# Recommender scoring: token and table embedding sums, three-layer MLP, sigmoid

A Trainium2 kernel in Tile, and a series of changes to it. Each change is traced through the code, then its result is given.

`Program` records every instruction with its on-chip regions, derives the semaphore waits from overlaps in recorded order, and emits everything inside one `tile_critical`. The main loop spends 11 steps on each tile of 128 rows. Pool gathers word rows in pairs and VectorE adds them in PSUM, while row fetches on the sync and scalar queues supply up to two of a tile's 32 token columns. The small tables are looked up as one-hot count matmuls against three-term bf16 copies of the tables, and the sums land in a ring of feature tiles `g`. Each feature tile is transposed into `x_ring`, and a paced MLP generator runs over blocks of tiles, using `ps_h` banks that go back to a free list once they have been read.

## The inputs

The reference program's inputs, by name, type and shape:

~~~text
r_token_idx: int32 [16384, 32]
r_mh1_idx: int32 [16384, 20]
r_mh2_idx: int32 [16384, 20]
r_mh3_idx: int32 [16384, 20]
r_oh1_idx: int32 [16384]
r_oh2_idx: int32 [16384]
r_oh3_idx: int32 [16384]
r_oh4_idx: int32 [16384]
L0_rec_word_emb: float32 [50000, 300]
L0_rec_emb_mh1: float32 [1000, 64]
L0_rec_emb_mh2: float32 [5000, 64]
L0_rec_emb_mh3: float32 [10000, 64]
L0_rec_emb_oh1: float32 [100, 64]
L0_rec_emb_oh2: float32 [50, 64]
L0_rec_emb_oh3: float32 [20, 64]
L0_rec_emb_oh4: float32 [1000, 64]
L0_rec_wide_mh1: float32 [1000, 1]
L0_rec_wide_mh2: float32 [5000, 1]
L0_rec_wide_mh3: float32 [10000, 1]
L0_rec_wide_oh1: float32 [100, 1]
L0_rec_wide_oh2: float32 [50, 1]
L0_rec_wide_oh3: float32 [20, 1]
L0_rec_wide_oh4: float32 [1000, 1]
L0_rec_W1: float32 [748, 1024]
L0_rec_b1: float32 [1024]
L0_rec_W2: float32 [1024, 512]
L0_rec_b2: float32 [512]
L0_rec_W3: float32 [512, 256]
L0_rec_b3: float32 [256]
L0_rec_Wd: float32 [256, 1]
L0_rec_bd: float32 [1]
~~~

## The kernel

This version passes the check below.

~~~python
from contextlib import ExitStack
from copy import replace
import concourse.bass as bass
import concourse.tile as tile
from concourse import mybir
from concourse.masks import make_identity
from concourse._compat import with_exitstack
F32 = mybir.dt.float32
BF16 = mybir.dt.bfloat16
FP8 = mybir.dt.float8e3
I32 = mybir.dt.int32
U32 = mybir.dt.uint32
U16 = mybir.dt.uint16
U8 = mybir.dt.uint8
SIZES = {F32: 4, I32: 4, U32: 4, BF16: 2, U16: 2, FP8: 1, U8: 1}
AF = mybir.ActivationFunctionType
ALU = mybir.AluOpType
AX = mybir.AxisListType
P = 128
N_TOK, TOK_D = 32, 300
N_MH, EMB = 20, 64
ROW = EMB + 1
D1, D2, D3 = 1024, 512, 256
TOK_GROUP = 2
TOK_LAG = 3
TOK_BUFS = 6
HOT_BUFS = 2
FETCH_FROM = 2
FETCH_STEPS = 14.25
FETCH_MARGIN = 3.0
FETCH_BUFS = 2
COLUMN_AHEAD = 4
COLUMN_LAG = 1
LOADS = 32
LANES = 8
ROW_SEMAPHORES = 8
SCALAR_FROM = 5
SCALAR_BEFORE, SCALAR_AFTER = 3.5, 2
SCALAR_RATE = SCALAR_BEFORE + SCALAR_AFTER
SCALAR_MARGIN = 5.0
SCALAR_LOADS = 16
ROW_BYTES = 4 * TOK_D
WAKE = 27
EARLY = 3
BLOCK = 256
LAYER_TILES = 3
TWOS, ONES = 12, 8
SLOTS = 2 * LAYER_TILES
FRONT_STEPS = 24
FRONT_PACE = 2.0
TILE_STEPS = 10.4
TILE_STEPS_SUMS = 8.5
TILE_STEPS_LAST = 9.0
STORE_LAG = 2
HALF = P // 2
UPPER = 256.0
COUNT = 64.0
N_SMALL = 3 * N_MH + 4
ONEHOT = 6
SPLIT = 7
PART = 3 * SPLIT
STEPS = -(-HALF // ONEHOT)
TABLE_PACE = 1.5
LAYER_TIME = 2.5
SMALL = ("e1", "o4", "e2", "e3", "o1", "o2", "o3")
WIDE_IN_FRONT = ("mh1", "mh3", "oh2", "oh4")
COLUMN = {f: k * ROW for k, f in enumerate(("e1", "e2", "e3", "o1", "o2", "o3", "o4"))}
TOK_AT = 7 * ROW
WIDE_AT = COLUMN["o4"]
G_COLS = TOK_AT + TOK_D
IDX_MH = N_TOK
IDX_COLS = N_TOK + N_SMALL
class Instruction:
    __slots__ = ("emit", "sequencer", "stream", "tick", "waits", "known", "signals", "value", "batch")
    def __init__(self, emit, sequencer, stream):
        self.emit, self.sequencer, self.stream = emit, sequencer, stream
        self.signals = False
        self.batch = [self]
    def knows(self, stream):
        return self.tick if stream == self.stream else self.known.get(stream, 0)
class Queue:
    def __init__(self, program, name, engine):
        self.program, self.name, self.engine = program, name, engine
    def __getattr__(self, method):
        def record(*args, **operands):
            aps = [x for x in args if isinstance(x, bass.AP)]
            named = {k: x for k, x in operands.items() if isinstance(x, bass.AP)}
            outs = [named.pop("out")] if "out" in named else [aps.pop(0)]
            call = getattr(self.engine, method)
            return self.program.record(
                lambda: call(*args, **operands), self.name, self.name, aps + list(named.values()), outs
            )
        return record
class Program:
    def __init__(self, tc):
        self.tc, self.nc = tc, tc.nc
        self.engines = {
            "PE": self.nc.tensor,
            "DVE": self.nc.vector,
            "ACT": self.nc.scalar,
            "POOL": self.nc.gpsimd,
            "SP": self.nc.sync,
        }
        self.tensor, self.vector, self.scalar, self.gpsimd = (
            Queue(self, name, self.engines[name]) for name in ("PE", "DVE", "ACT", "POOL")
        )
        self.streams, self.in_order, self.ticks, self.members = {}, [], [], []
        for name in ("PE", "DVE", "ACT", "POOL", "SPq", "ACTq"):
            self.stream(name, True)
        self.known = {name: {} for name in self.engines}
        self.accesses, self.program = {}, []
        self.lanes = 0
        self.taken = {}
    def stream(self, name, in_order=False):
        if name not in self.streams:
            self.streams[name] = len(self.in_order)
            self.in_order.append(in_order)
            self.ticks.append(0)
            self.members.append([])
        return self.streams[name]
    @staticmethod
    def region(ap):
        size = SIZES[ap.dtype]
        pitch = size_of(ap.tensor)
        at = int(ap.offset) * size
        p0, b0 = divmod(at, pitch)
        dims = [(int(step), int(n)) for step, n in ap.ap]
        span = sum((n - 1) * abs(step) for step, n in dims[1:])
        return p0, p0 + dims[0][1], b0, b0 + (span + 1) * size
    def record(self, emit, sequencer, stream, reads, writes, clear=(), batch=None):
        ins = Instruction(emit, sequencer, self.stream(stream))
        if batch is not None:
            batch.append(ins)
            ins.batch = batch
        needed = {}
        def need(other):
            other = other.batch[-1]
            if other.batch is ins.batch:
                return
            if other.stream == ins.stream and stream == "PE":
                return
            best = needed.get(other.stream)
            if best is None or best.tick < other.tick:
                needed[other.stream] = other
        regions = [(self.region(ap), ap.tensor.name, False) for ap in reads if on_chip(ap)]
        regions += [(self.region(ap), ap.tensor.name, True) for ap in writes if on_chip(ap)]
        for (p0, p1, b0, b1), name, write in regions:
            for (q0, q1, c0, c1, wrote, _), other in self.accesses.get(name, {}).items():
                if (write or wrote) and p0 < q1 and q0 < p1 and b0 < c1 and c0 < b1:
                    need(other)
            if name in self.taken and not write and sequencer != "PE":
                banks, bank = self.taken.pop(name)
                banks.free.append(bank)
        for other in clear:
            need(other)
        known = self.known[sequencer]
        waits = [o for s, o in needed.items() if known.get(s, 0) < o.tick]
        waits = [
            o
            for o in waits
            if not any(d is not o and d.knows(o.stream) >= o.tick for d in waits)
        ]
        if waits:
            known = dict(known)
            for o in waits:
                for s, tick in o.known.items():
                    if known.get(s, 0) < tick:
                        known[s] = tick
                known[o.stream] = max(known.get(o.stream, 0), o.tick)
                o.signals = True
            self.known[sequencer] = known
        ins.waits = waits
        self.ticks[ins.stream] += 1
        ins.tick = self.ticks[ins.stream]
        ins.known = known
        self.members[ins.stream].append(ins)
        for region, name, write in regions:
            p0, p1, b0, b1 = region
            held = self.accesses.setdefault(name, {})
            if write:
                for key in [
                    k for k in held if p0 <= k[0] and k[1] <= p1 and b0 <= k[2] and k[3] <= b1
                ]:
                    if held[key] is not ins:
                        del held[key]
        for region, name, write in regions:
            self.accesses[name][(*region, write, ins.stream)] = ins
        self.program.append(ins)
        return ins
    def dma(self, queue, lane=None, **operands):
        name = "SP" if queue is self.nc.sync else "ACT"
        clear = ()
        if lane is None:
            lane = f"lane{self.lanes % LANES}"
            self.lanes += 1
            before = self.members[self.stream(lane)]
            clear = before[-1:]
        out, in_ = operands["out"], operands["in_"]
        return self.record(lambda: queue.dma_start(**operands), name, lane, [in_], [out], clear)
    def row(self, queue, lane, out, value, table, batch):
        name = "SP" if queue is self.nc.sync else "ACT"
        def emit():
            source = table[:, bass.ds(value(), ROW_BYTES)]
            def whole(ap):
                return [replace(a, ant_dge_precooked=True) for a in queue.lower_ap_dma(ap)]
            return queue.add_instruction(
                mybir.InstDMACopy(
                    name=self.nc.get_next_instruction_name(),
                    engine=queue.engine,
                    mode="Copy",
                    ins=whole(source),
                    outs=whole(out),
                    ant_dge_precooked=True,
                    queue=f"q{name if name == 'SP' else 'Act'}DynamicHW",
                )
            )
        return self.record(emit, name, lane, [], [out], batch=batch)
    def gather(self, lane, out, table, index, batch, buffer):
        def emit():
            return self.nc.gpsimd.indirect_dma_start(
                out=out,
                out_offset=None,
                in_=table,
                in_offset=bass.IndirectOffsetOnAxis(ap=index, axis=0),
            )
        return self.record(emit, "POOL", lane, [index], [out if batch else buffer], batch=batch)
    def load(self, queue, offsets, limit):
        name = "SP" if queue is self.nc.sync else "ACT"
        engine = mybir.EngineType.SP if name == "SP" else mybir.EngineType.Activation
        values = []
        def emit():
            loads, found = self.nc.values_load_multi_w_load_instructions(
                offsets,
                engines=[engine],
                min_val=0,
                max_val=limit,
                skip_runtime_bounds_check_because="the indices are rows of the table",
            )
            values.extend(found)
            return loads
        self.record(emit, name, name + "q", [offsets], [])
        return values
    def emit(self, last):
        semaphores = {}
        counts = [0] * len(self.in_order)
        def semaphore(s):
            if s not in semaphores:
                name = next(n for n, k in self.streams.items() if k == s)
                semaphores[s] = self.tc.alloc_semaphore(f"sem_{name}")
            return semaphores[s]
        for s, ordered in enumerate(self.in_order):
            if any(not ordered or i.signals for i in self.members[s]):
                semaphore(s)
        def wait(engine, waits):
            for k in range(0, len(waits), 2):
                ins = engine.wait_ge(semaphore(waits[k].stream), waits[k].value)
                for o in waits[k + 1 : k + 2]:
                    ins.wait_op(semaphore(o.stream), o.value, "sem-ge")
        with self.tc.tile_critical():
            for ins in self.program:
                engine, waits = self.engines[ins.sequencer], ins.waits
                load = self.in_order[ins.stream] and ins.stream >= self.streams["SPq"]
                on_it = [] if load else waits[:1]
                wait(engine, waits[len(on_it) :])
                made = ins.emit()
                if load:
                    made = made[-1]
                for o in on_it:
                    made.wait_op(semaphore(o.stream), o.value, "sem-ge")
                s = ins.stream
                if not self.in_order[s]:
                    counts[s] += 16
                    made.then_inc(semaphore(s), 16)
                elif ins.signals:
                    counts[s] += 1
                    made.then_inc(semaphore(s), 1)
                ins.value = counts[s]
                assert counts[s] < 32768
            wait(self.engines["SP"], last)
def size_of(tensor):
    n = 1
    for d in list(tensor.shape)[1:]:
        n *= int(d)
    return n * SIZES[tensor.dtype]
def on_chip(ap):
    return ap.space in (bass.MemoryType.SB, bass.MemoryType.PSUM)
class Banks:
    def __init__(self, program, pool, shape, name, bufs):
        self.program = program
        self.free = [
            pool.tile(shape, F32, name=f"{name}{k}", tag=f"{name}{k}") for k in range(bufs)
        ]
    def next(self):
        if not self.free:
            self.flush()
        bank = self.free.pop(0)
        self.program.taken[bank.tensor.name] = (self, bank)
        return bank
class Ring:
    def __init__(self, pool, shape, dtype, name, bufs):
        self.all = [
            pool.tile(shape, dtype, name=f"{name}{k}", tag=f"{name}{k}") for k in range(bufs)
        ]
        self.used = 0
    def next(self):
        self.used += 1
        return self.all[(self.used - 1) % len(self.all)]
    @property
    def slot(self):
        return (self.used - 1) % len(self.all)
@with_exitstack
def kernel_body(
    ctx: ExitStack,
    tc: tile.TileContext,
    idx: bass.AP,
    word: bass.AP,
    mh1: bass.AP,
    mh2: bass.AP,
    mh3: bass.AP,
    oh1: bass.AP,
    oh2: bass.AP,
    oh3: bass.AP,
    oh4: bass.AP,
    w1: bass.AP,
    b1: bass.AP,
    w2: bass.AP,
    b2: bass.AP,
    w3: bass.AP,
    b3: bass.AP,
    wd: bass.AP,
    bd: bass.AP,
    out: bass.AP,
):
    nc = tc.nc
    B = out.shape[0]
    NSUB, N = BLOCK // P, LAYER_TILES * P
    M1, M2, M3 = D1 // P, D2 // P, D3 // P
    NK = 6
    tables = {"e1": mh1, "o4": oh4, "e2": mh2, "e3": mh3, "o1": oh1, "o2": oh2, "o3": oh3}
    slices, n_h = {}, 0
    for f in SMALL:
        n = -(-tables[f].shape[0] // P)
        slices[f] = (n_h, n_h + n)
        n_h += n
    program = Program(tc)
    core, nc = nc, program
    pool = ctx.enter_context(tc.tile_pool(name="sbuf", bufs=1))
    psum = ctx.enter_context(tc.tile_pool(name="psum", bufs=1, space=bass.MemoryType.PSUM))
    def tile_of(shape, dtype, name):
        return pool.tile(shape, dtype, name=name, tag=name)
    tokp = Ring(pool, [P, TOK_GROUP * TOK_D], F32, "tok_rows", TOK_BUFS)
    idxp = Ring(pool, [P, NSUB, N_TOK], I32, "it", 4)
    ix_tile = tile_of([P, 2, N_SMALL], I32, "ix")
    low_tile = tile_of([P, max(2 * N_SMALL, n_h)], I32, "low")
    keys_tile = tile_of([P, max(4 * N_SMALL, n_h)], BF16, "keys")
    scp = Ring(pool, [P, P, 2, 2], BF16, "sc", 2)
    ohp = Ring(pool, [P, 2 * ONEHOT, n_h], BF16, "hot", HOT_BUFS)
    cp = Ring(pool, [P, n_h, HALF], U16, "cnt", 2)
    fp = Ring(pool, [P, TOK_D], F32, "fetched", FETCH_BUFS)
    fa = Ring(pool, [P, TOK_D], F32, "fetched_scalar", FETCH_BUFS)
    gp = Ring(pool, [P, G_COLS], F32, "g", 3)
    wp = Ring(pool, [P, 1], F32, "wide", 2)
    x_ring = tile_of([P, SLOTS, NK, P], F32, "x")
    shared = {
        "even": tile_of([P, max(M2 * N, PART * ROW)], F32, "even"),
        "odd": tile_of([P, max(M1 * N, PART * ROW)], F32, "odd"),
    }
    ps_h = Banks(program, psum, [P, 512], "ph", 2)
    ps_c = Banks(program, psum, [P, 2, 512], "pc", 2)
    pg_tile = psum.tile([P, 512], F32, name="pg", tag="pg")
    own = psum.tile([P, 512], F32, name="own", tag="own")
    chunk_rows = [
        [(0, 300, 428)],
        [(0, 428, 556)],
        [(0, 556, 684)],
        [(1, 684, 748), (1 + EMB, 0, TOK_D - 2 * P)],
        [(0, TOK_D - 2 * P, TOK_D - P)],
        [(0, TOK_D - P, TOK_D)],
    ]
    chunk_k = [max(at + b - a for at, a, b in rows) for rows in chunk_rows]
    chunk_at = [1, 1 + 2 * ROW, 1 + 4 * ROW, WIDE_AT, G_COLS - 2 * P, G_COLS - P]
    N_EARLY = 3
    def sync_dma(**operands):
        return program.dma(core.sync, **operands)
    ident = tile_of([P, P], F32, "ident")
    make_identity(nc, ident)
    ident_bf = tile_of([P, P], BF16, "ident_bf")
    nc.vector.tensor_copy(ident_bf, ident)
    scale = tile_of([P, NK], F32, "scale")
    nc.vector.memset(scale, 1.0)
    nc.vector.memset(scale[:, 0:1], 1.0 / N_MH)
    nc.vector.memset(scale[0:EMB, 1:2], 1.0 / N_MH)
    nc.vector.memset(scale[:, 4:6], 1.0 / N_TOK)
    nc.vector.tensor_reduce(scale[:, 3:4], ident[:, 0 : 1 + EMB], AX.X, ALU.add)
    nc.vector.tensor_scalar(
        scale[:, 3:4], scale[:, 3:4], 1.0 - 1.0 / N_TOK, 1.0 / N_TOK, op0=ALU.mult, op1=ALU.add
    )
    tok_sum = own[:, 128 : 128 + TOK_D]
    iota_i = low_tile[:, 0:n_h]
    nc.gpsimd.iota(iota_i, pattern=[[1, n_h]], base=0, channel_multiplier=0)
    iota_s = keys_tile[:, 0:n_h]
    nc.vector.tensor_copy(iota_s, iota_i)
    nc.vector.tensor_copy(own[:, 0 : n_h // 2], iota_s.bitcast(F32))
    iota = own[:, 0 : n_h // 2].bitcast(BF16)
    first = tile_of([P, 1, N_SMALL], I32, "first")
    lookups = [("e1", N_MH), ("e2", N_MH), ("e3", N_MH), ("o1", 1), ("o2", 1), ("o3", 1), ("o4", 1)]
    at = 0
    for f, n in lookups:
        nc.vector.memset(first[:, :, at : at + n], slices[f][0])
        at += n
    terms = tile_of([P, n_h, 3 * ROW], BF16, "terms")
    early_use = fa.all[-1]
    minus_count = early_use[:, 0 : P // 2].bitcast(BF16)
    nc.vector.tensor_single_scalar(minus_count, ident, -1.0 / COUNT, op=ALU.mult)
    zeros = early_use[:, P // 2 : P // 2 + ROW]
    nc.vector.memset(zeros, 0.0)
    def load_tables(part0, tag):
        raw = shared[tag][:, 0 : PART * ROW].rearrange("p (h d) -> p h d", d=ROW)
        for f in SMALL:
            table, (h0, h1) = tables[f], slices[f]
            full, rest = divmod(table.shape[0], P)
            a, b = max(h0, part0), min(h0 + full, part0 + PART)
            if a < b:
                sync_dma(
                    out=raw[:, a - part0 : b - part0, :],
                    in_=table[(a - h0) * P : (b - h0) * P, :].rearrange("(h p) d -> p h d", p=P),
                )
            if rest and part0 <= h0 + full < part0 + PART:
                sync_dma(out=raw[rest:P, h0 + full - part0, :], in_=zeros[rest:P, :])
                sync_dma(out=raw[0:rest, h0 + full - part0, :], in_=table[full * P :, :])
        return raw
    def convert_tables():
        tags = ("even", "odd")
        parts = range(0, n_h, PART)
        raws = [load_tables(parts[k], tags[k]) for k in range(2)]
        yield
        pieces = []
        for k, part0 in enumerate(parts):
            for at in range(part0, min(part0 + PART, n_h), SPLIT):
                pieces.append((k, at, min(at + SPLIT, part0 + PART, n_h)))
        def term(p, c):
            _, a, b = pieces[p]
            return terms[:, a:b, c * ROW : (c + 1) * ROW]
        def rows(p):
            k, a, b = pieces[p]
            return raws[k][:, a - parts[k] : b - parts[k], :]
        def make(p, c):
            if c == 0:
                nc.scalar.activation(term(p, 0), rows(p), AF.Copy, scale=COUNT)
                return
            _, a, b = pieces[p]
            left = ps_h.next()[:, 0 : (b - a) * ROW].rearrange("p (h d) -> p h d", d=ROW)
            nc.tensor.matmul(left, ident, rows(p), start=True, stop=False)
            for k in range(c):
                nc.tensor.matmul(left, minus_count, term(p, k), start=False, stop=(k == c - 1))
            nc.scalar.activation(term(p, c), left, AF.Copy, scale=COUNT)
        for step in range(len(pieces) + 2):
            for c in (2, 1, 0):
                if 0 <= step - c < len(pieces):
                    make(step - c, c)
            k, _, b = pieces[min(max(step - 2, 0), len(pieces) - 1)]
            if step >= 2 and b in parts and k + 2 < len(parts):
                raws.append(load_tables(parts[k + 2], tags[k % 2]))
            yield 1
    w1_sb = tile_of([P, NK, D1], F32, "w1_sb")
    w2_sb = tile_of([P, M1, D2], F32, "w2_sb")
    w3_sb = tile_of([P, M2, D3], F32, "w3_sb")
    wd_sb = tile_of([P, M3], F32, "wd_sb")
    b1_sb = tile_of([P, M1], F32, "b1_sb")
    b2_sb = tile_of([P, M2], F32, "b2_sb")
    b3_sb = tile_of([P, M3], F32, "b3_sb")
    bd_sb = tile_of([1, 1], F32, "bd_sb")
    def load_weights():
        nc.vector.memset(w1_sb[0:1, 3, :], 0.0)
        for k, rows in enumerate(chunk_rows):
            for at, a, b in rows:
                sync_dma(out=w1_sb[at : at + b - a, k, :], in_=w1[a:b, :])
        sync_dma(out=w2_sb, in_=w2.rearrange("(k p) m -> p k m", p=P))
        sync_dma(out=w3_sb, in_=w3.rearrange("(k p) m -> p k m", p=P))
        for sb, dram in ((wd_sb, wd), (b1_sb, b1), (b2_sb, b2), (b3_sb, b3), (bd_sb, bd)):
            sync_dma(out=sb, in_=dram)
    g_of = {}
    def features(t):
        if t not in g_of:
            g_of[t] = gp.next()
        return g_of[t]
    tiles_all = B // P
    n_groups = N_TOK // TOK_GROUP
    n_all = B // P * n_groups + TOK_LAG
    summed = set()
    token_indices = {}
    def add_up(t, q, rows):
        a, b = rows
        if q == 0:
            nc.vector.tensor_add(tok_sum, a, b)
        else:
            nc.vector.tensor_add(tok_sum, tok_sum, a)
            to = tok_sum
            if q == n_groups - 1:
                to = features(t)[:, TOK_AT:G_COLS]
                summed.add(t)
            nc.vector.tensor_add(to, tok_sum, b)
    def tokens():
        under_way = []
        for n in range(n_all):
            if n < n_all - TOK_LAG:
                t, q = divmod(n, n_groups)
                it = token_indices[t // NSUB][:, t % NSUB, :].bitcast(U32)
                tok_rows, batch = tokp.next(), []
                rows = []
                for r in range(TOK_GROUP):
                    j = q * TOK_GROUP + r
                    if (t, j) in fetched:
                        rows.insert(0, fetched.pop((t, j)))
                        continue
                    assert (t, j) not in asked
                    rows.append(tok_rows[:, r * TOK_D : (r + 1) * TOK_D])
                    program.gather(f"gather{tokp.slot}", rows[-1], word, it[:, j : j + 1], batch, tok_rows)
                under_way.append((t, q, rows))
            if n >= TOK_LAG:
                add_up(*under_way.pop(0))
            yield 1
    fetched, columns, asked = {}, {}, set()
    all_columns = tile_of([P, P], I32, "columns")
    uses = {True: 0, False: 0}
    rings = {True: 0, False: 0}
    word_bytes = word.bitcast(U8).rearrange("n d -> (n d)").unsqueeze(0)
    last_offset = (word.shape[0] - 1) * ROW_BYTES
    def load_column(t, j, by_scalar):
        at = 32 * (uses[by_scalar] % 2) + (64 if by_scalar else 0)
        uses[by_scalar] += 1
        columns[t, j] = all_columns[at : at + 1, :]
        asked.add((t, j))
        program.dma(
            core.scalar if by_scalar else core.sync,
            out=columns[t, j],
            in_=idx[t * P : (t + 1) * P, j : j + 1].rearrange("n o -> o n"),
        )
    def column_offsets(t, j):
        column = columns[t, j]
        low = ROW_BYTES & -ROW_BYTES
        nc.vector.tensor_single_scalar(column, column, ROW_BYTES // low, op=ALU.mult)
        nc.vector.tensor_single_scalar(column, column, low.bit_length() - 1, op=ALU.logical_shift_left)
    def fetch(t, j, by_scalar, loads):
        queue, ring = (core.scalar, fa) if by_scalar else (core.sync, fp)
        tile_rows = ring.next()
        rows = tile_rows.bitcast(U8)
        lane = f"{'ACT' if by_scalar else 'SP'}rows{rings[by_scalar] % ROW_SEMAPHORES}"
        rings[by_scalar] += 1
        column, batch = columns.pop((t, j)), []
        for p0 in range(0, P, loads):
            values = program.load(queue, column[:, p0 : p0 + loads], last_offset)
            yield 0
            for p in range(p0, p0 + loads):
                program.row(queue, lane, rows[p : p + 1, :], lambda values=values: values.pop(0), word_bytes, batch)
                if p == P - 1:
                    fetched[t, j] = tile_rows
                yield 1
    class RowFetches:
        def __init__(self, j, by_scalar, first, steps, last, loads):
            self.j, self.by_scalar, self.loads = j, by_scalar, loads
            self.due = []
            tiles_free = list(range(last))
            start = float(first)
            while True:
                end = start + steps
                t = next((t for t in tiles_free if wanted_at(t) >= end + FETCH_MARGIN), None)
                if t is None:
                    break
                tiles_free = [u for u in tiles_free if u > t]
                self.due.append((start, t))
                start = end
            self.open = list(self.due)
            self.rows = None
        def prepare(self, step):
            for start, t in self.due:
                if step == int(start) - COLUMN_AHEAD:
                    load_column(t, self.j, self.by_scalar)
                if step == int(start) - COLUMN_LAG:
                    column_offsets(t, self.j)
        def begin(self, step):
            while self.rows is None and self.open and step >= self.open[0][0]:
                self.rows = fetch(self.open.pop(0)[1], self.j, self.by_scalar, self.loads)
        def one(self, step):
            self.begin(step)
            if self.rows is None:
                return False
            made = next(self.rows, None)
            while made == 0:
                made = next(self.rows, None)
            if made is None:
                self.rows = None
                return self.one(step)
            return True
    class Paced_rows:
        def __init__(self, fetches, steps):
            self.fetches, self.steps, self.done = fetches, steps, 0
        def to(self, now):
            if not self.fetches.due:
                return
            target = P * (now - self.fetches.due[0][0]) / self.steps
            while self.done < target and self.fetches.one(now):
                self.done += 1
    def load_indices(blk):
        b0 = blk * BLOCK
        it = idxp.next()
        sync_dma(
            out=it, in_=idx[b0 : b0 + BLOCK, 0:N_TOK].rearrange("(s p) c -> p s c", p=P)
        )
        ix = ix_tile
        sync_dma(
            out=ix, in_=idx[b0 : b0 + BLOCK, IDX_MH:IDX_COLS].rearrange("(p f) c -> p f c", f=2)
        )
        token_indices[blk] = it
        return ix
    def lookup_keys(ix):
        low = low_tile[:, 0 : 2 * N_SMALL].rearrange("p (w c) -> p w c", w=2)
        nc.vector.tensor_single_scalar(low, ix, P - 1, op=ALU.bitwise_and)
        nc.vector.tensor_single_scalar(ix, ix, 7, op=ALU.logical_shift_right)
        keys = keys_tile[:, 0 : 4 * N_SMALL].rearrange("p (w c) -> p w c", w=2)
        view = keys.rearrange("p w (f c) -> p w f c", f=2)
        nc.vector.tensor_copy(view[:, 0], low)
        nc.vector.tensor_add(view[:, 1], ix, first.to_broadcast([P, 2, N_SMALL]))
        return keys
    def key_columns(keys):
        two = ps_c.next()
        pk = two[:, 0, 0:P].bitcast(BF16).rearrange("p (w c) -> p w c", w=2)
        for w in range(2):
            nc.tensor.transpose(pk[:, w, :], keys[:, w, :], ident_bf)
        sc = scp.next()
        def evict():
            nc.vector.tensor_copy(
                sc.rearrange("p c w d -> p w c d"), pk.unsqueeze(3).to_broadcast([P, 2, P, 2])
            )
        return sc, evict
    def one_hots(sc, s, i):
        b = i * ONEHOT
        rows = min(ONEHOT, HALF - b)
        hot = ohp.next()
        shape = [P, 2 * rows, n_h // 2, 2]
        at = s * HALF + b
        nc.vector.tensor_tensor(
            hot[:, 0 : 2 * rows, :].rearrange("p i (n d) -> p i n d", d=2),
            iota.rearrange("p (n d) -> p n d", d=2).unsqueeze(1).to_broadcast(shape),
            sc[:, at : at + rows].rearrange("p b w d -> p (b w) d").unsqueeze(2).to_broadcast(shape),
            ALU.is_equal,
        )
        upper = hot.rearrange("p (k w) n -> p k w n", w=2)[HALF:P, 0:rows, 0, 0:P]
        nc.scalar.activation(upper, upper, AF.Copy, scale=UPPER)
        return hot
    def counts(cnt, hot, i):
        b = i * ONEHOT
        rows = min(ONEHOT, HALF - b)
        n = rows // 2
        pc = ps_c.next()
        for k in range(rows):
            at = k % n * n_h
            nc.tensor.matmul(
                pc[:, k // n, at : at + n_h], hot[:, 2 * k, 0:P], hot[:, 2 * k + 1, :], start=True, stop=True
            )
        nc.scalar.activation(
            cnt[:, :, b : b + rows].rearrange("l h (g k) -> l h g k", g=2),
            pc[:, :, 0 : n * n_h].rearrange("l g (k h) -> l h g k", h=n_h),
            AF.Copy,
        )
    def field_columns(g, pair):
        a, b = COLUMN[pair[0]], COLUMN[pair[-1]]
        by_field = g[:, 0:TOK_AT].rearrange("p (f d) -> p f d", d=ROW)
        return by_field[:, a // ROW : b // ROW + 1 : max((b - a) // ROW, 1)]
    def small_sums(t, cnt):
        by_slice = cnt.bitcast(FP8)
        for i in (0, 2, 4, 6):
            pair = SMALL[i : i + 2]
            n = len(pair)
            pg = pg_tile[:, 0 : 2 * 3 * ROW].rearrange("p (f d) -> p f d", f=2)
            def evict(pair=pair, n=n, pg=pg):
                nc.vector.tensor_reduce(
                    field_columns(features(t), pair),
                    pg[:, 0:n, :].rearrange("p f (c d) -> p f d c", c=3),
                    AX.X,
                    ALU.add,
                )
            for j, f in enumerate(pair):
                h0, h1 = slices[f]
                for h in range(h0, h1):
                    nc.tensor.matmul(
                        pg[:, j, :], by_slice[:, h, :], terms[:, h, :], start=(h == h0), stop=(h == h1 - 1)
                    )
                    yield evict if f == pair[-1] and h == h1 - 1 else None
    def wide_term(g):
        wide = wp.next()
        nc.vector.tensor_reduce(
            wide,
            g[:, 2 * ROW - 1 : 8 * ROW - 1].rearrange("p (c d) -> p c d", d=2 * ROW)[:, :, 0:2],
            AX.XY,
            ALU.add,
        )
        nc.vector.tensor_add(g[:, WIDE_AT : WIDE_AT + 1], wide, g[:, 0:1])
    class Block:
        def __init__(self, first, n):
            self.first, self.n, self.missing = first, n * P, NK * n
            at = first % SLOTS
            self.x = x_ring[:, at : at + n]
        def transpose(self, t, ks):
            at = t - self.first
            g = features(t)
            n = 3
            banks = len(ks) // n
            if banks > 1:
                two = ps_c.next()
            else:
                two = ps_h.next()[:, 0 : n * P].unsqueeze(1)
            pt = two[:, :, 0 : n * P].rearrange("p a (c b) -> p a c b", c=n)
            for j, k in enumerate(ks):
                c = chunk_at[k]
                nc.tensor.transpose(pt[:, j // n, j % n, :], g[:, c : c + P], ident)
            self.missing -= len(ks)
            def evict():
                nc.vector.tensor_tensor(
                    self.x[:, at, ks[0] : ks[-1] + 1, :].rearrange("p (a c) b -> p a c b", a=banks),
                    pt,
                    scale[:, ks[0] : ks[-1] + 1]
                    .rearrange("p (a c) -> p a c", a=banks)
                    .unsqueeze(3)
                    .to_broadcast([P, banks, n, P]),
                    ALU.mult,
                )
            return evict
        def chunk(self, k):
            return self.x[: chunk_k[k], :, k, :]
        def wide(self):
            return self.x[0:1, :, 3, :]
    def early_part(block):
        part = []
        for pair in range(2):
            two = ps_c.next()
            part += [two[:, 0, :], two[:, 1, :]]
        part.append(pg_tile)
        for m, to in enumerate(part):
            for k in range(N_EARLY):
                nc.tensor.matmul(
                    to[:, 0 : block.n],
                    w1_sb[: chunk_k[k], k, m * P : (m + 1) * P],
                    block.chunk(k)[:, 0],
                    start=(k == 0),
                    stop=False,
                )
        return part
    pending, rows_out, stores = [], [], []
    def flush_rows():
        while rows_out:
            rows_out.pop(0)()
    def flush_stores(all_of_them=False):
        for entry in list(stores):
            entry[0] -= 1
            if all_of_them or entry[0] < 0:
                stores.remove(entry)
                entry[1]()
    def flush_outputs():
        while pending:
            pending.pop(0)()
    ps_h.flush = flush_outputs
    def N_of(src):
        return src.shape[-1] * (src.shape[1] if len(src.shape) == 3 else 1)
    def layer(dst, weights, bias, srcs, n_out, part=None):
        n = N_of(srcs[0])
        for m in range(n_out):
            if rows_out:
                if m:
                    flush_rows()
                else:
                    flush_outputs()
            begun = part is not None and m < len(part)
            ph = part[m] if begun else ps_h.next()
            for k, src in enumerate(srcs):
                if begun and k < N_EARLY:
                    continue
                if k == len(srcs) - 1:
                    flush_outputs()
                to = ph[:, 0:n]
                if len(src.shape) == 3:
                    to = to.rearrange("p (a b) -> p a b", b=P)
                nc.tensor.matmul(
                    to,
                    weights[: src.shape[0], k, m * P : (m + 1) * P],
                    src,
                    start=(k == 0),
                    stop=(k == len(srcs) - 1),
                )
                if k < len(srcs) - 1:
                    yield 1
            def evict(m=m, ph=ph):
                nc.scalar.activation(dst()[:, m, 0:n], ph[:, 0:n], AF.Relu, bias=bias[:, m : m + 1])
            pending.append(evict)
            yield 1
    def mlp(block, part=None):
        n = block.n
        hidden = {}
        def h(name, m, tag):
            def get():
                if name not in hidden:
                    hidden[name] = shared[tag][:, 0 : m * N].rearrange("p (m n) -> p m n", m=m)
                return hidden[name]
            return get
        h1, h2, h3 = h("h1", M1, "odd"), h("h2", M2, "even"), h("h3", M3, "odd")
        yield from layer(h1, w1_sb, b1_sb, [block.chunk(k) for k in range(NK)], M1, part)
        yield from layer(h2, w2_sb, b2_sb, [h1()[:, k, 0:n] for k in range(M1)], M2)
        flush_outputs()
        yield from layer(h3, w3_sb, b3_sb, [h2()[:, k, 0:n] for k in range(M2)], M3)
        def finish():
            po = ps_h.next()
            po = po[0:1, 0:n].rearrange("o (a b) -> o a b", b=P)
            y = block.wide()
            nc.tensor.matmul(po, ident[0:1, 0:1], y, start=True, stop=False)
            for k in range(M3):
                nc.tensor.matmul(
                    po,
                    wd_sb[:, k : k + 1],
                    h3()[:, k, 0:n].rearrange("p (a b) -> p a b", b=P),
                    start=False,
                    stop=(k == M3 - 1),
                )
            nc.scalar.activation(y, po, AF.Sigmoid, bias=bd_sb)
            b0 = block.first * P
            def store():
                sync_dma(out=out[b0 : b0 + n, :].rearrange("(a b) o -> o a b", b=P), in_=y)
            stores.append([STORE_LAG, store])
        rows_out.append(finish)
    class Paced:
        def __init__(self, gen, size=1):
            self.gen, self.size, self.done = gen, size, 0
        def to(self, size):
            while self.done < size:
                work = next(self.gen, self)
                if work is self:
                    return
                self.done += (work or 0) * self.size
        def finish(self):
            for _ in self.gen:
                pass
    n_of = {f: slices[f][1] - slices[f][0] for f in SMALL}
    sizes_of_pairs = [sum(n_of[f] for f in SMALL[i : i + 2]) for i in (0, 2, 4, 6)]
    large = -(-sizes_of_pairs[1] // 6)
    early_sums = {1: sizes_of_pairs[0], 9: sizes_of_pairs[2], **{i: large for i in range(3, 7)}}
    early_sums[7] = sizes_of_pairs[1] - 5 * large
    late_sums = {2: large, 10: sizes_of_pairs[3]}
    sums_done = [0]
    for i in range(STEPS):
        sums_done.append(min(sums_done[-1] + early_sums.get(i, 0) + late_sums.get(i, 0), n_h))
    later = []
    def run_sums(gen, n, step, due):
        for _ in range(n):
            evict = next(gen, None)
            if evict:
                later.append((due, evict))
    def flush(step):
        for entry in [e for e in later if e[0] <= step]:
            later.remove(entry)
            entry[1]()
    tiles = B // P
    n_steps = tiles * STEPS + WAKE
    mlp_work = NK * M1 + M1 * M2 + M2 * M3
    sizes = [LAYER_TILES] * ((tiles - 2 * TWOS - ONES) // LAYER_TILES) + [2] * TWOS + [1] * ONES
    ends = [n for k, size in enumerate(sizes) for n in [sum(sizes[: k + 1])] * size]
    block_of = {}
    front = FRONT_STEPS * FRONT_PACE
    pace = (n_all - front) / (n_steps - FRONT_STEPS)
    def tokens_by(step):
        return min(FRONT_PACE * step, front + pace * (step - FRONT_STEPS))
    def summed_at(t):
        n = n_groups * (t + 1) + TOK_LAG
        return n / FRONT_PACE if n < front else FRONT_STEPS + (n - front) / pace
    def wanted_at(t):
        return summed_at(t) - 1.0
    by_sync = RowFetches(N_TOK - 1, False, summed_at(FETCH_FROM) - FETCH_STEPS - FETCH_MARGIN, FETCH_STEPS, tiles - 1, LOADS)
    scalar_steps = P / SCALAR_RATE
    by_scalar = RowFetches(
        N_TOK - 2, True, int(summed_at(SCALAR_FROM) - scalar_steps - SCALAR_MARGIN), scalar_steps, tiles - 2, SCALAR_LOADS
    )
    sync_rows = Paced_rows(by_sync, FETCH_STEPS)
    def scalar_rows(step, n):
        for _ in range(n):
            by_scalar.one(step)
    def speed(step):
        left = n_steps - step
        return 1 / (TILE_STEPS if left > WAKE else TILE_STEPS_SUMS if left > STEPS + EARLY else TILE_STEPS_LAST)
    def start(block):
        layers = Paced(mlp(block), LAYER_TIME * block.n / P)
        layers.total = mlp_work * layers.size
        return layers
    def block_for(t):
        if t not in block_of:
            n = ends[t] - t
            block = Block(t, n)
            block_of.update({t + k: block for k in range(n)})
        return block_of[t]
    ix = load_indices(0)
    toks = Paced(tokens())
    tables_on_chip = convert_tables()
    next(tables_on_chip)
    tables_on_chip = Paced(tables_on_chip)
    sc, evict = key_columns(lookup_keys(ix))
    evict()
    hot = one_hots(sc, 0, 0)
    layers, cnt, sums, waiting, complete = None, None, None, [], []
    for step in range(n_steps):
        t, i = divmod(step, STEPS)
        s = t % NSUB
        blk = t // NSUB + 1
        more = blk * NSUB < tiles
        if i == 0:
            sums = small_sums(t - 1, cnt) if 1 <= t <= tiles else None
            if t < tiles:
                if s == 0 and t:
                    sc = next_sc
                cnt = cp.next()
        if t < tiles:
            hot_now = hot
            if more and s == 0 and i == 0:
                ix = load_indices(blk)
            if more and s == 0 and i == 8:
                next_keys = lookup_keys(ix)
            by_sync.prepare(step)
            by_scalar.prepare(step)
            scalar_rows(step, int(SCALAR_BEFORE * (step + 1)) - int(SCALAR_BEFORE * step))
            if i < STEPS - 1:
                hot = one_hots(sc, s, i + 1)
            elif t + 1 < tiles:
                hot = one_hots(next_sc if s == NSUB - 1 else sc, (s + 1) % NSUB, 0)
            scalar_rows(step, SCALAR_AFTER)
            sync_rows.to(step + 0.5)
            flush_outputs()
            counts(cnt, hot_now, i)
            sync_rows.to(step + 1)
            tables_on_chip.to(TABLE_PACE * (step - 2))
            if t == 1 and i == STEPS - 1:
                load_weights()
        else:
            flush_outputs()
            sync_rows.to(step + 1)
        if sums:
            run_sums(sums, early_sums.get(i, 0), step, step)
        outputs = list(rows_out)
        if waiting and step >= waiting[0][0]:
            _, k, ks = waiting[0]
            if k in summed or ks[0] < N_EARLY and k == tiles - 1:
                waiting.pop(0)
                block = block_for(k)
                later.append((step, block.transpose(k, ks)))
                if not block.missing:
                    complete.append(block)
                    completed = step
        if complete and layers is None and step > completed:
            layers, target = start(complete.pop(0)), 0
        toks.to(tokens_by(step + 1))
        if t < tiles and more and s == 1 and i == (5 if t > 1 else 9):
            next_sc, evict = key_columns(next_keys)
            later.append((step, evict))
        ahead = 0
        if sums:
            ahead = n_h * (i + 1) / STEPS - sums_done[i + 1]
        if layers:
            target += mlp_work * LAYER_TIME * speed(step)
            layers.to(target + ahead)
            if layers.done >= layers.total:
                layers.finish()
                target -= layers.total
                layers = start(complete.pop(0)) if complete else None
        if sums:
            run_sums(sums, late_sums.get(i, 0), step, step + 1)
        flush(step)
        if outputs and rows_out[: len(outputs)] == outputs:
            flush_rows()
        flush_stores()
        if i == 0 and 2 <= t <= tiles + 1:
            wide_term(features(t - 2))
            if t - 2 < tiles - 1:
                waiting.append((step + 2, t - 2, range(NK)))
            else:
                waiting.append((step + 1, t - 2, range(N_EARLY)))
                waiting.append((step + 2, t - 2, range(N_EARLY, NK)))
        if step == n_steps - EARLY:
            part = early_part(block_of[tiles - 1])
    while complete or layers:
        if layers:
            layers.finish()
        layers = Paced(mlp(complete.pop(0))) if complete else None
    flush_outputs()
    flush_rows()
    for _, k, ks in waiting:
        block = block_for(k)
        block.transpose(k, ks)()
    Paced(mlp(block, part)).finish()
    flush_outputs()
    flush_rows()
    flush_stores(True)
    program.emit([program.members[program.stream(f"lane{k}")][-1] for k in range(LANES)])
def kernel(**inputs):
    import numpy as np
    import concourse.bacc as bacc
    from concourse.bass_utils import run_bass_kernel_spmd
    a = {k: np.asarray(v) for k, v in inputs.items()}
    def w(name):
        return a["L0_rec_" + name]
    batch = a["r_token_idx"].shape[0]
    indices = [a["r_token_idx"], a["r_mh1_idx"], a["r_mh2_idx"], a["r_mh3_idx"]]
    indices += [a[f"r_oh{i}_idx"][:, None] for i in (1, 2, 3, 4)]
    laid = {"idx": np.concatenate(indices, axis=1), "word_emb": w("word_emb")}
    for t in ("mh1", "mh2", "mh3", "oh1", "oh2", "oh3", "oh4"):
        row = [w("emb_" + t), w("wide_" + t)]
        laid[t] = np.concatenate(row[::-1] if t in WIDE_IN_FRONT else row, axis=1)
    for i in (1, 2, 3):
        laid[f"W{i}"] = w(f"W{i}")
        laid[f"b{i}"] = w(f"b{i}").reshape(-1, P).T
    laid["Wd"] = w("Wd").reshape(-1, P).T
    laid["bd"] = w("bd").reshape(1, 1)
    nc = bacc.Bacc("TRN2", target_bir_lowering=False, num_devices=1)
    arrays, args = {}, []
    for name, x in laid.items():
        x = np.ascontiguousarray(x)
        arrays[f"in_{name}_dram"] = x
        args.append(
            nc.dram_tensor(
                f"in_{name}_dram", x.shape, mybir.dt.from_np(x.dtype), kind="ExternalInput"
            ).ap()
        )
    args.append(nc.dram_tensor("out_0_dram", (batch, 1), F32, kind="ExternalOutput").ap())
    with tile.TileContext(nc) as tc:
        kernel_body(tc, *args)
    r = run_bass_kernel_spmd(nc, [arrays], core_ids=[0])
    return r.results[0]["out_0_dram"]
~~~

## The check

Each version is built for the chip and then run in the instruction-level simulator with its race detector on. The run must end, and the outputs must be finite and agree with the reference within bounds. A version can fail by a data race (a PSUM bank conflict among them), a semaphore race, a deadlock, NaN or inf, wrong values, a read of memory that it has not written, or a refusal by the build. The simulator fills memory that was never written with NaN and refuses most reads of bytes that still belong to an earlier tile. Tile gives a tile its slot at its first write; tiles of one tag take their slots in the order in which the code first writes them, while other ready work may be reordered; a deadlock over slots is found when the kernel is built.

## Change 1, to the kernel above

~~~diff
--- before.py
+++ after.py
@@ -22,11 +22,11 @@
 ROW = EMB + 1
 D1, D2, D3 = 1024, 512, 256
 TOK_GROUP = 2
-TOK_LAG = 3
-TOK_BUFS = 6
+TOK_LAG = 2
+TOK_BUFS = 3
 HOT_BUFS = 2
 FETCH_FROM = 2
-FETCH_STEPS = 14.25
+FETCH_STEPS = 13.75
 FETCH_MARGIN = 3.0
 FETCH_BUFS = 2
 COLUMN_AHEAD = 4
@@ -35,7 +35,7 @@
 LANES = 8
 ROW_SEMAPHORES = 8
 SCALAR_FROM = 5
-SCALAR_BEFORE, SCALAR_AFTER = 3.5, 2
+SCALAR_BEFORE, SCALAR_AFTER = 0, 0
 SCALAR_RATE = SCALAR_BEFORE + SCALAR_AFTER
 SCALAR_MARGIN = 5.0
 SCALAR_LOADS = 16
@@ -43,8 +43,8 @@
 WAKE = 27
 EARLY = 3
 BLOCK = 256
-LAYER_TILES = 3
-TWOS, ONES = 12, 8
+LAYER_TILES = 4
+TWOS, ONES = 4, 4
 SLOTS = 2 * LAYER_TILES
 FRONT_STEPS = 24
 FRONT_PACE = 2.0
@@ -357,8 +357,7 @@
     ohp = Ring(pool, [P, 2 * ONEHOT, n_h], BF16, "hot", HOT_BUFS)
     cp = Ring(pool, [P, n_h, HALF], U16, "cnt", 2)
     fp = Ring(pool, [P, TOK_D], F32, "fetched", FETCH_BUFS)
-    fa = Ring(pool, [P, TOK_D], F32, "fetched_scalar", FETCH_BUFS)
-    gp = Ring(pool, [P, G_COLS], F32, "g", 3)
+    gp = Ring(pool, [P, G_COLS], F32, "g", 2)
     wp = Ring(pool, [P, 1], F32, "wide", 2)
     x_ring = tile_of([P, SLOTS, NK, P], F32, "x")
     shared = {
@@ -409,7 +408,7 @@
         nc.vector.memset(first[:, :, at : at + n], slices[f][0])
         at += n
     terms = tile_of([P, n_h, 3 * ROW], BF16, "terms")
-    early_use = fa.all[-1]
+    early_use = fp.all[-1]
     minus_count = early_use[:, 0 : P // 2].bitcast(BF16)
     nc.vector.tensor_single_scalar(minus_count, ident, -1.0 / COUNT, op=ALU.mult)
     zeros = early_use[:, P // 2 : P // 2 + ROW]
@@ -542,7 +541,7 @@
         nc.vector.tensor_single_scalar(column, column, ROW_BYTES // low, op=ALU.mult)
         nc.vector.tensor_single_scalar(column, column, low.bit_length() - 1, op=ALU.logical_shift_left)
     def fetch(t, j, by_scalar, loads):
-        queue, ring = (core.scalar, fa) if by_scalar else (core.sync, fp)
+        queue, ring = core.sync, fp
         tile_rows = ring.next()
         rows = tile_rows.bitcast(U8)
         lane = f"{'ACT' if by_scalar else 'SP'}rows{rings[by_scalar] % ROW_SEMAPHORES}"
@@ -873,7 +872,7 @@
     def wanted_at(t):
         return summed_at(t) - 1.0
     by_sync = RowFetches(N_TOK - 1, False, summed_at(FETCH_FROM) - FETCH_STEPS - FETCH_MARGIN, FETCH_STEPS, tiles - 1, LOADS)
-    scalar_steps = P / SCALAR_RATE
+    scalar_steps = P / SCALAR_RATE if SCALAR_RATE else 1e6
     by_scalar = RowFetches(
         N_TOK - 2, True, int(summed_at(SCALAR_FROM) - scalar_steps - SCALAR_MARGIN), scalar_steps, tiles - 2, SCALAR_LOADS
     )
~~~

The change drops the ScalarE-queue row fetches and their `fa` ring, shrinks the token and `gp` rings, shortens the sync fetch period, and makes MLP blocks up to four tiles. Two things are to be checked: whether each `fp` buffer, including the one serving as `early_use`, is refilled only after its last reader is recorded, and whether `features(t)` is transposed before `features(t + 2)` is written.

`by_sync` starts near step 8.7 in `fp.all[0]` and reaches `early_use` 13.75 steps later. `counts` puts `3 * n_h` columns into 512, so `n_h` is at most 170, the conversion has at most 25 pieces, and its last `minus_count` read falls by step 20, which is safe. A fetched tile, though, is summed about 4 to 15 steps after `end`, while its buffer is retaken 13.75 after; a late one loses a few rows of one token in 32.

The larger fault is in `gp`. Take T tiles, at least 32. With two buffers, `features(T - 1)` reuses `features(T - 3)`. `small_sums` for T - 1 starts in step 11T, and its `e1`, `o4` evict is recorded in step 11T + 1. Tile T - 3 is summed 33 iterations before the end at step 11T + 27. With `pace` above 1.31 that is under 25.2 steps, so `summed` gains it in step 11T + 1 or later. `waiting` is tested before `toks.to`, so the transpose follows in step 11T + 2 or later and reads other rows' embeddings. From T = 84 on, `pace` is above 1.4 and tile T - 5, summed 65 iterations before the end, is caught in the same way: its `e1`, `o4` columns are overwritten in step 11T - 21, and it is transposed in step 11T - 19 or later.

Verdict: it gives wrong values.

Result: the version gave wrong values.

~~~text
output 0 (16384, 1): relative error 2.211e-02 (under 2e-2 is asked for); farthest at (15783, 0): 0.5066268444061279 for 0.6381462216377258
~~~

## Change 2, to the kernel above

This one passes the check and is taken as given; a later change starts from it.

~~~diff
--- before.py
+++ after.py
@@ -1,5 +1,4 @@
 from contextlib import ExitStack
-from copy import replace
 import concourse.bass as bass
 import concourse.tile as tile
 from concourse import mybir
@@ -25,8 +24,8 @@
 TOK_LAG = 3
 TOK_BUFS = 6
 HOT_BUFS = 2
-FETCH_FROM = 2
-FETCH_STEPS = 14.25
+FETCH_FROM = 4
+FETCH_STEPS = 14.5
 FETCH_MARGIN = 3.0
 FETCH_BUFS = 2
 COLUMN_AHEAD = 4
@@ -34,11 +33,11 @@
 LOADS = 32
 LANES = 8
 ROW_SEMAPHORES = 8
-SCALAR_FROM = 5
-SCALAR_BEFORE, SCALAR_AFTER = 3.5, 2
+SCALAR_FROM = 8
+SCALAR_BEFORE, SCALAR_AFTER = 3, 2
 SCALAR_RATE = SCALAR_BEFORE + SCALAR_AFTER
 SCALAR_MARGIN = 5.0
-SCALAR_LOADS = 16
+SCALAR_LOADS = 8
 ROW_BYTES = 4 * TOK_D
 WAKE = 27
 EARLY = 3
@@ -200,20 +199,7 @@
     def row(self, queue, lane, out, value, table, batch):
         name = "SP" if queue is self.nc.sync else "ACT"
         def emit():
-            source = table[:, bass.ds(value(), ROW_BYTES)]
-            def whole(ap):
-                return [replace(a, ant_dge_precooked=True) for a in queue.lower_ap_dma(ap)]
-            return queue.add_instruction(
-                mybir.InstDMACopy(
-                    name=self.nc.get_next_instruction_name(),
-                    engine=queue.engine,
-                    mode="Copy",
-                    ins=whole(source),
-                    outs=whole(out),
-                    ant_dge_precooked=True,
-                    queue=f"q{name if name == 'SP' else 'Act'}DynamicHW",
-                )
-            )
+            return queue.dma_start(out=out, in_=table[:, bass.ds(value(), ROW_BYTES)])
         return self.record(emit, name, lane, [], [out], batch=batch)
     def gather(self, lane, out, table, index, batch, buffer):
         def emit():
@@ -872,10 +858,10 @@
         return n / FRONT_PACE if n < front else FRONT_STEPS + (n - front) / pace
     def wanted_at(t):
         return summed_at(t) - 1.0
-    by_sync = RowFetches(N_TOK - 1, False, summed_at(FETCH_FROM) - FETCH_STEPS - FETCH_MARGIN, FETCH_STEPS, tiles - 1, LOADS)
+    by_sync = RowFetches(N_TOK - 1, False, summed_at(FETCH_FROM) - FETCH_STEPS - FETCH_MARGIN, FETCH_STEPS, 0, LOADS)
     scalar_steps = P / SCALAR_RATE
     by_scalar = RowFetches(
-        N_TOK - 2, True, int(summed_at(SCALAR_FROM) - scalar_steps - SCALAR_MARGIN), scalar_steps, tiles - 2, SCALAR_LOADS
+        N_TOK - 2, True, int(summed_at(SCALAR_FROM) - scalar_steps - SCALAR_MARGIN), scalar_steps, 0, SCALAR_LOADS
     )
     sync_rows = Paced_rows(by_sync, FETCH_STEPS)
     def scalar_rows(step, n):
@@ -922,7 +908,7 @@
                 next_keys = lookup_keys(ix)
             by_sync.prepare(step)
             by_scalar.prepare(step)
-            scalar_rows(step, int(SCALAR_BEFORE * (step + 1)) - int(SCALAR_BEFORE * step))
+            scalar_rows(step, SCALAR_BEFORE)
             if i < STEPS - 1:
                 hot = one_hots(sc, s, i + 1)
             elif t + 1 < tiles:
~~~

## Change 3, on top of change 2

This one passes the check and is taken as given; later changes start from it.

~~~diff
--- before.py
+++ after.py
@@ -70,11 +70,10 @@
 IDX_MH = N_TOK
 IDX_COLS = N_TOK + N_SMALL
 class Instruction:
-    __slots__ = ("emit", "sequencer", "stream", "tick", "waits", "known", "signals", "value", "batch")
+    __slots__ = ("emit", "sequencer", "stream", "tick", "waits", "known", "signals", "value")
     def __init__(self, emit, sequencer, stream):
         self.emit, self.sequencer, self.stream = emit, sequencer, stream
         self.signals = False
-        self.batch = [self]
     def knows(self, stream):
         return self.tick if stream == self.stream else self.known.get(stream, 0)
 class Queue:
@@ -126,15 +125,13 @@
         dims = [(int(step), int(n)) for step, n in ap.ap]
         span = sum((n - 1) * abs(step) for step, n in dims[1:])
         return p0, p0 + dims[0][1], b0, b0 + (span + 1) * size
-    def record(self, emit, sequencer, stream, reads, writes, clear=(), batch=None):
+    def record(self, emit, sequencer, stream, reads, writes, clear=()):
         ins = Instruction(emit, sequencer, self.stream(stream))
-        if batch is not None:
-            batch.append(ins)
-            ins.batch = batch
         needed = {}
         def need(other):
-            other = other.batch[-1]
-            if other.batch is ins.batch:
+            if not self.in_order[other.stream]:
+                other = self.members[other.stream][-1]
+            if other is ins:
                 return
             if other.stream == ins.stream and stream == "PE":
                 return
@@ -196,12 +193,12 @@
             clear = before[-1:]
         out, in_ = operands["out"], operands["in_"]
         return self.record(lambda: queue.dma_start(**operands), name, lane, [in_], [out], clear)
-    def row(self, queue, lane, out, value, table, batch):
+    def row(self, queue, lane, out, value, table):
         name = "SP" if queue is self.nc.sync else "ACT"
         def emit():
             return queue.dma_start(out=out, in_=table[:, bass.ds(value(), ROW_BYTES)])
-        return self.record(emit, name, lane, [], [out], batch=batch)
-    def gather(self, lane, out, table, index, batch, buffer):
+        return self.record(emit, name, lane, [], [out])
+    def gather(self, lane, out, table, index):
         def emit():
             return self.nc.gpsimd.indirect_dma_start(
                 out=out,
@@ -209,7 +206,7 @@
                 in_=table,
                 in_offset=bass.IndirectOffsetOnAxis(ap=index, axis=0),
             )
-        return self.record(emit, "POOL", lane, [index], [out if batch else buffer], batch=batch)
+        return self.record(emit, "POOL", lane, [index], [out])
     def load(self, queue, offsets, limit):
         name = "SP" if queue is self.nc.sync else "ACT"
         engine = mybir.EngineType.SP if name == "SP" else mybir.EngineType.Activation
@@ -492,7 +489,7 @@
             if n < n_all - TOK_LAG:
                 t, q = divmod(n, n_groups)
                 it = token_indices[t // NSUB][:, t % NSUB, :].bitcast(U32)
-                tok_rows, batch = tokp.next(), []
+                tok_rows = tokp.next()
                 rows = []
                 for r in range(TOK_GROUP):
                     j = q * TOK_GROUP + r
@@ -501,7 +498,7 @@
                         continue
                     assert (t, j) not in asked
                     rows.append(tok_rows[:, r * TOK_D : (r + 1) * TOK_D])
-                    program.gather(f"gather{tokp.slot}", rows[-1], word, it[:, j : j + 1], batch, tok_rows)
+                    program.gather(f"gather{tokp.slot}", rows[-1], word, it[:, j : j + 1])
                 under_way.append((t, q, rows))
             if n >= TOK_LAG:
                 add_up(*under_way.pop(0))
@@ -533,12 +530,12 @@
         rows = tile_rows.bitcast(U8)
         lane = f"{'ACT' if by_scalar else 'SP'}rows{rings[by_scalar] % ROW_SEMAPHORES}"
         rings[by_scalar] += 1
-        column, batch = columns.pop((t, j)), []
+        column = columns.pop((t, j))
         for p0 in range(0, P, loads):
             values = program.load(queue, column[:, p0 : p0 + loads], last_offset)
             yield 0
             for p in range(p0, p0 + loads):
-                program.row(queue, lane, rows[p : p + 1, :], lambda values=values: values.pop(0), word_bytes, batch)
+                program.row(queue, lane, rows[p : p + 1, :], lambda values=values: values.pop(0), word_bytes)
                 if p == P - 1:
                     fetched[t, j] = tile_rows
                 yield 1
@@ -858,10 +855,10 @@
         return n / FRONT_PACE if n < front else FRONT_STEPS + (n - front) / pace
     def wanted_at(t):
         return summed_at(t) - 1.0
-    by_sync = RowFetches(N_TOK - 1, False, summed_at(FETCH_FROM) - FETCH_STEPS - FETCH_MARGIN, FETCH_STEPS, 0, LOADS)
+    by_sync = RowFetches(N_TOK - 1, False, summed_at(FETCH_FROM) - FETCH_STEPS - FETCH_MARGIN, FETCH_STEPS, tiles, LOADS)
     scalar_steps = P / SCALAR_RATE
     by_scalar = RowFetches(
-        N_TOK - 2, True, int(summed_at(SCALAR_FROM) - scalar_steps - SCALAR_MARGIN), scalar_steps, 0, SCALAR_LOADS
+        N_TOK - 2, True, int(summed_at(SCALAR_FROM) - scalar_steps - SCALAR_MARGIN), scalar_steps, tiles - 2, SCALAR_LOADS
     )
     sync_rows = Paced_rows(by_sync, FETCH_STEPS)
     def scalar_rows(step, n):
~~~

## Change 4, on top of change 3

~~~diff
--- before.py
+++ after.py
@@ -392,7 +392,7 @@
         nc.vector.memset(first[:, :, at : at + n], slices[f][0])
         at += n
     terms = tile_of([P, n_h, 3 * ROW], BF16, "terms")
-    early_use = fa.all[-1]
+    early_use = gp.all[-1]
     minus_count = early_use[:, 0 : P // 2].bitcast(BF16)
     nc.vector.tensor_single_scalar(minus_count, ident, -1.0 / COUNT, op=ALU.mult)
     zeros = early_use[:, P // 2 : P // 2 + ROW]
@@ -489,7 +489,7 @@
             if n < n_all - TOK_LAG:
                 t, q = divmod(n, n_groups)
                 it = token_indices[t // NSUB][:, t % NSUB, :].bitcast(U32)
-                tok_rows = tokp.next()
+                tok_rows, batch = tokp.next(), []
                 rows = []
                 for r in range(TOK_GROUP):
                     j = q * TOK_GROUP + r
~~~

The change places `minus_count` and `zeros` in the last `gp` buffer instead of the last `fa` buffer, and adds an unused `batch` list in `tokens`. Two things are to be checked: whether the last matmul reading `minus_count` is recorded before `features(2)` is first written, and whether every `load_tables` DMA that reads `zeros` is likewise recorded before that write.

`minus_count` is read by the matmuls of `make` inside `convert_tables`, which iterates `len(pieces) + 2` times. `counts` places three groups of `n_h` columns in 512, so `n_h` is at most 170, giving at most 25 pieces and 27 iterations. `TABLE_PACE * (step - 2)` is 27 at step 20, so the last such matmul is recorded by then. `features(2)` is the third `gp.next()`, hence `gp.all[-1]`. Its first writer is `add_up(2, 15, ...)` in iteration 50, and `tokens_by(step + 1)` never exceeds `2 * (step + 1)`, so that runs in step 25 or later. `small_sums` for tile 2 starts at step 33.

`zeros` is set by `memset` before any `load_tables` call. Two parts are loaded ahead of the loop and the rest inside the same generator, so these DMAs are also recorded by step 20.

The two constants occupy columns 0 to 128 of 755. When an evict of tile 2 overwrites them, `record` finds the held reads and makes VectorE wait for any that its earlier waits do not cover. The list `batch` is never read.

Verdict: it passes the check.

Result: the version passed the check.

## Change 5, on top of change 3

~~~diff
--- before.py
+++ after.py
@@ -108,7 +108,6 @@
         self.known = {name: {} for name in self.engines}
         self.accesses, self.program = {}, []
         self.lanes = 0
-        self.taken = {}
     def stream(self, name, in_order=False):
         if name not in self.streams:
             self.streams[name] = len(self.in_order)
@@ -127,13 +126,12 @@
         return p0, p0 + dims[0][1], b0, b0 + (span + 1) * size
     def record(self, emit, sequencer, stream, reads, writes, clear=()):
         ins = Instruction(emit, sequencer, self.stream(stream))
+        ordered = self.in_order[ins.stream]
         needed = {}
-        def need(other):
-            if not self.in_order[other.stream]:
-                other = self.members[other.stream][-1]
+        def need(other, raw):
             if other is ins:
                 return
-            if other.stream == ins.stream and stream == "PE":
+            if ordered and other.stream == ins.stream and (not raw or stream == "PE"):
                 return
             best = needed.get(other.stream)
             if best is None or best.tick < other.tick:
@@ -143,12 +141,9 @@
         for (p0, p1, b0, b1), name, write in regions:
             for (q0, q1, c0, c1, wrote, _), other in self.accesses.get(name, {}).items():
                 if (write or wrote) and p0 < q1 and q0 < p1 and b0 < c1 and c0 < b1:
-                    need(other)
-            if name in self.taken and not write and sequencer != "PE":
-                banks, bank = self.taken.pop(name)
-                banks.free.append(bank)
+                    need(other, wrote)
         for other in clear:
-            need(other)
+            need(other, True)
         known = self.known[sequencer]
         waits = [o for s, o in needed.items() if known.get(s, 0) < o.tick]
         waits = [
@@ -267,18 +262,6 @@
     return n * SIZES[tensor.dtype]
 def on_chip(ap):
     return ap.space in (bass.MemoryType.SB, bass.MemoryType.PSUM)
-class Banks:
-    def __init__(self, program, pool, shape, name, bufs):
-        self.program = program
-        self.free = [
-            pool.tile(shape, F32, name=f"{name}{k}", tag=f"{name}{k}") for k in range(bufs)
-        ]
-    def next(self):
-        if not self.free:
-            self.flush()
-        bank = self.free.pop(0)
-        self.program.taken[bank.tensor.name] = (self, bank)
-        return bank
 class Ring:
     def __init__(self, pool, shape, dtype, name, bufs):
         self.all = [
@@ -325,8 +308,6 @@
         n = -(-tables[f].shape[0] // P)
         slices[f] = (n_h, n_h + n)
         n_h += n
-    program = Program(tc)
-    core, nc = nc, program
     pool = ctx.enter_context(tc.tile_pool(name="sbuf", bufs=1))
     psum = ctx.enter_context(tc.tile_pool(name="psum", bufs=1, space=bass.MemoryType.PSUM))
     def tile_of(shape, dtype, name):
@@ -348,8 +329,8 @@
         "even": tile_of([P, max(M2 * N, PART * ROW)], F32, "even"),
         "odd": tile_of([P, max(M1 * N, PART * ROW)], F32, "odd"),
     }
-    ps_h = Banks(program, psum, [P, 512], "ph", 2)
-    ps_c = Banks(program, psum, [P, 2, 512], "pc", 2)
+    ps_h = Ring(psum, [P, 512], F32, "ph", 2)
+    ps_c = Ring(psum, [P, 2, 512], F32, "pc", 2)
     pg_tile = psum.tile([P, 512], F32, name="pg", tag="pg")
     own = psum.tile([P, 512], F32, name="own", tag="own")
     chunk_rows = [
@@ -363,6 +344,8 @@
     chunk_k = [max(at + b - a for at, a, b in rows) for rows in chunk_rows]
     chunk_at = [1, 1 + 2 * ROW, 1 + 4 * ROW, WIDE_AT, G_COLS - 2 * P, G_COLS - P]
     N_EARLY = 3
+    program = Program(tc)
+    core, nc = nc, program
     def sync_dma(**operands):
         return program.dma(core.sync, **operands)
     ident = tile_of([P, P], F32, "ident")
@@ -742,7 +725,6 @@
     def flush_outputs():
         while pending:
             pending.pop(0)()
-    ps_h.flush = flush_outputs
     def N_of(src):
         return src.shape[-1] * (src.shape[1] if len(src.shape) == 3 else 1)
     def layer(dst, weights, bias, srcs, n_out, part=None):
~~~

The change replaces `Banks` by `Ring` for `ps_h` and `ps_c`, makes `need` wait on the conflicting instruction itself, and skips same-stream waits on ordered streams unless the earlier access wrote. Two things are to be checked: whether a `gather` lane's count at a waited value proves that the needed half of `tok_rows` landed, and whether each rotated `ps_h` bank's pending `evict` is recorded before reuse.

`tokens` issues two gathers per group on one lane, one for each half of `tok_rows`, and `emit` counts 16 for each. In tile 0, q = 1 uses `gather1`: the first half ends at 16, the second at 32. Neither half has an earlier access, so Pool issues the second without waiting for the first. `add_up` then records `tensor_add(tok_sum, tok_sum, a)`, which reads the first half alone. `need` now keeps that half's own gather, so VectorE waits for 16 with both transfers in flight. The Trainium skill's page "DMA: Bandwidth & Descriptors" says that engines post their increments independently and that two transfers sharing a semaphore can fill a count together. Sixteen therefore proves neither half.

`Ring.next` for `ps_h` ignores `pending`. When `layer` calls `flush_rows` at m = 1, `finish` takes the second bank and m = 1 receives m = 0's. If that evict is still pending, matmuls overwrite the bank first. This second fault comes later, since no `layer` runs before a block has been transposed.

Verdict: it fails with a semaphore race.

Result: the version failed with a semaphore race.

~~~text
SemaphoreRace: DVE (I-219) waits for semaphore $115 sem_gather1 >= 16, which can be met by Pool (I-176) (incremented it to 16) and also by Pool (I-179) (incremented it to 32): on hardware the wait may pass after either.
~~~
